# A change to a kernel

A Trainium2 kernel in raw Bass. Each change is traced through the code before it is run; then its result is given, and at the end why.

## The inputs

From the reference program:

~~~python
kernel_name = 'mk_adj_preln_d2_adj_256_64c5e9'
_drawn_inputs = setup_inputs
def setup_inputs(seed: int = 0):
    np.random.seed(seed)
    _w = jnp.asarray
    def _rec_inputs():
        import jax
        import jax.numpy as jnp
        _gk = jax.random.key(seed)
        x = -0.0002928 + 1 * jax.random.normal(jax.random.fold_in(_gk, 1), (8, 2048, 256), jnp.float32)
        _w = (1.0 + jnp.arange(2048, dtype=jnp.float32)) ** -0.5
        _w = _w / _w.mean()
        _pij = jnp.clip(0.00195312 * _w[:, None] * _w[None, :], 0.0, 1.0)
        _a = jax.random.uniform(jax.random.fold_in(_gk, 2), (8, 2048, 2048)) < _pij
        adj = _a.astype(jnp.int32)
        return x, adj
    x, adj = _rec_inputs()
    def _L0_gnn_setup():
        import jax, jax.numpy as jnp
        import numpy as np
        NEG_INF = -1000000000.0
        LEAKY_SLOPE = 0.2
        key = jax.random.key(seed)
        k1, k2, k3, k4, k5 = jax.random.split(key, 5)
        B, N, F_in, F_out = (8, 2048, 256, 256)
        x = jax.random.normal(k1, (B, N, F_in), dtype=jnp.float32)
        adj = jax.random.randint(k2, (B, N, N), 0, 2, dtype=jnp.int32)
        W = jax.random.normal(k3, (F_out, F_in), dtype=jnp.float32) * 0.05
        a_src = jax.random.normal(k4, (F_out,), dtype=jnp.float32) * 0.05
        a_dst = jax.random.normal(k5, (F_out,), dtype=jnp.float32) * 0.05
        return {'x': x, 'adj': adj, 'W': W, 'a_src': a_src, 'a_dst': a_dst}
    _L0_gnn_all = _L0_gnn_setup()
    _L0_gnn_in = {k: v for k, v in _L0_gnn_all.items() if k in ('W', 'a_src', 'a_dst', )}
    del _L0_gnn_all
    def _L1_gnn_setup():
        import jax, jax.numpy as jnp
        import numpy as np
        NEG_INF = -9000000000000000.0
        ALPHA = 0.2
        key = jax.random.key(seed)
        k1, k2, k3, k4 = jax.random.split(key, 4)
        B, N, C_IN, C_OUT, H = (8, 2048, 256, 256, 4)
        node_feats = jax.random.normal(k1, (B, N, C_IN), dtype=jnp.float32)
        adj_matrix = jax.random.randint(k2, (B, N, N), 0, 2, dtype=jnp.int32)
        eye = jnp.eye(N, dtype=jnp.int32)[None]
        adj_matrix = jnp.maximum(adj_matrix, eye)
        W = jax.random.normal(k3, (C_OUT, C_IN), dtype=jnp.float32) * (1.414 / np.sqrt(C_IN))
        b = jnp.zeros((C_OUT,), dtype=jnp.float32)
        a = jax.random.normal(k4, (H, 2 * (C_OUT // H)), dtype=jnp.float32) * 0.1
        return {'node_feats': node_feats, 'adj_matrix': adj_matrix, 'W': W, 'b': b, 'a': a}
    _L1_gnn_all = _L1_gnn_setup()
    _L1_gnn_in = {k: v for k, v in _L1_gnn_all.items() if k in ('W', 'b', 'a', )}
    del _L1_gnn_all
    return {
        "x": x,
        "adj": adj,
        "L0_gnn_W": _L0_gnn_in["W"],
        "L0_gnn_a_src": _L0_gnn_in["a_src"],
        "L0_gnn_a_dst": _L0_gnn_in["a_dst"],
        "L1_gnn_W": _L1_gnn_in["W"],
        "L1_gnn_b": _L1_gnn_in["b"],
        "L1_gnn_a": _L1_gnn_in["a"],
    }
def setup_inputs(seed=0):
    import zlib
    import numpy as np
    out = dict(_drawn_inputs(seed))
    spreads = {'L1_gnn_b': (0.0, 0.1)}
    factors = {}
    for name, (base, spread) in spreads.items():
        noise = np.random.default_rng([zlib.crc32(name.encode()), seed]).standard_normal(out[name].shape)
        drawn = base * np.exp(spread * noise) if base else spread * noise
        out[name] = jnp.asarray(drawn.astype(out[name].dtype))
    for name, factor in factors.items():
        out[name] = (out[name] * factor).astype(out[name].dtype)
    return out
~~~

## The kernel

This version passes the check below. Parts that the changes do not touch are left out, as marked.

~~~python
import concourse.bass as bass
from concourse import mybir
from contextlib import ExitStack
def gat_two_layers(nc: bass.Bass, x_in: bass.AP, adj: bass.AP, W0: bass.AP, a0_src: bass.AP, a0_dst: bass.AP,
                   W1: bass.AP, b1: bass.AP, a1: bass.AP, out: bass.AP):
    fp32, bf16, fp16 = mybir.dt.float32, mybir.dt.bfloat16, mybir.dt.float16
    u8, i8, u32, fp8 = mybir.dt.uint8, mybir.dt.int8, mybir.dt.uint32, mybir.dt.float8e4
    ALU, ACT, AX = mybir.AluOpType, mybir.ActivationFunctionType, mybir.AxisListType
    B, N, F = x_in.shape
    P = 128
    KC = F // P
    NJ = N // P
    CH = 4
    NC = NJ // CH
    CI = CH * P
    H = a1.shape[0]
# ... lines 17 to 23 left out
    JG = 4
    G = NJ // JG
    HG = H * G
# ... lines 27 to 31 left out
    CF = C + 1
    NS, NN = 3 * CF, 2 * CF
    ROWS = CH
    LOW = 2.0 ** 11
    LEAKY = 0.2
# ... lines 37 to 42 stand in the diff
        events = []
        for h in range(H):
            last = h == H - 1
# ... lines 46 to 61 stand in the diff
        return vec, [i for i in range(HG) if i not in vec]
    def vector_order(kind, events):
        work = [e for e in events if e[0] in ("A", "G", "X1")]
        own = compared(kind)[0]
        out_order = []
        for i, e in enumerate(work):
            nxt = work[i + 1] if i + 1 < len(work) else None
            if e[0] == "A":
                if nxt and nxt[0] == "G" and G * nxt[1] + nxt[2] not in own:
                    out_order += [("N", nxt[1], nxt[2]), e, ("S", nxt[1], nxt[2])]
                else:
                    out_order += [e]
            elif e[0] == "X1":
# ... lines 75 to 86 left out
    with ctx:
        def sb(name, shape, dt=fp32):
            return ctx.enter_context(nc.sbuf_tensor(name, shape, dt))
# ... lines 90 to 96 left out
        AT_NUMS = AT_NUMA + CH * (F + 1) * 4
# ... lines 98 to 111 left out
        split = part(AT_NUMS, CH * H * CF * 4, fp32).rearrange("p (j e) -> p j e", e=CF)
        squares = part(AT_NUMS, KC * F * 4, fp32).rearrange("p (k f) -> p k f", k=KC)
        assert AT_C + 2 * CH * F * 4 <= AT_NUMS
        assert 2 * CI <= E1 * 4
        c0 = sb("c0", [P, JG // 2, 2 * CI], u8)
        mask = sb("mask", [P, MSLOTS, NJ // 2, 2 * CI], u8)
        xb = sb("xb", [P, XSLOTS, CH, F])
        S0 = sb("S0", [P, NJ, E0])
        Sw = sb("Sw", [P, NJ, H, 3, CF], bf16)
        Sv = sb("Sv", [P, NJ, H, 2, CF], fp16)
        Rb = sb("Rb", [P, H + 1, CI])
        adj_rows = sb("adj_rows", [P, ROWS, N], fp8)
        WT = [sb("WT0", [P, KC, E0]), sb("WT1", [P, KC, E1])]
        a_cols = sb("a_cols", [P, KC, 2 + 2 * H])
# ... lines 126 to 132 stand in the diff
        stats = sb("stats", [P, 3, CH, 6])
        mv = sb("mv", [P, 3, CH, 2])
# ... lines 135 to 145 left out
        scale = sb("scale", [P, H])
# ... lines 147 to 149 left out
        dd = [sb("dd0", [P, NJ, 1]), sb("dd1", [P, NJ, H])]
        ss = [sb("ss0", [P, NJ, 1]), sb("ss1", [P, NJ, H])]
# ... lines 152 to 163 stand in the diff
        S_AT = ((0, 0), (0, NS), (1, 0), (2, 0))
        N_AT = ((1, NS), (1, NS + NN), (2, NS), (2, NS + NN))
        def sums(kind, h):
            return accA if kind == "B" and h % 2 == 0 else accB
        names = """w_loaded consts prep_t prep_e bound setup x_loaded0 x_loaded1 x_loaded2 x_loaded3 adj0 adj1 adj2 adj3
            mask_in0 mask_in1 mask_in2 mask_in3
            stats_done0 stats_done1 mv_ready0 mv_ready1 ve_ready0 ve_ready1 rstd_ready0 rstd_ready1
            norm_ready0 norm_ready1 y_ready yt_turned yt_ready feat_done feat_moved0 feat_moved1
# ... lines 172 to 182 stand in the diff
            if L == 0:
                return S0[:, :, F + col:F + col + 1]
            return S1.rearrange("p j (h e) -> p j h e", h=H)[:, :, :, C + col]
        def layer_index(ph, L):
            return 2 * ph if L == 0 else 2 * ph - 1
        def compares_before(kind, n):
            if kind == "B":
                first = NC * (B - 1)
# ... lines 191 to 217 stand in the diff
        def wait_alone(eng, s, value):
            wait(eng, s, value)
            eng.sem_inc(S["passed"], 1)
        def phases_written_out(eng, features, steps, first_chunk):
            features("A", 0)
            first_chunk()
            steps("A", STEP_A_FIRST, 0, 0)
            for c in range(1, NC):
                steps("A", STEP_A, 0, c)
            steps("A", STEP_A_END, 0, NC - 1)
            for ph in range(1, B):
                features("AB", ph)
                for c in range(NC):
                    steps("AB", STEP_AB if ph < B - 1 or c < NC - 2 else STEP_AB_NO_LOAD, ph, c)
            features("B", B)
            for c in range(NC):
                steps("B", STEP_B, B, c)
# ... lines 235 to 237 left out
            steps("A", STEP_A_FIRST, 0, 0)
            with eng.Fori(1, NC) as c:
                steps("A", STEP_A, 0, c)
            steps("A", STEP_A_END, 0, NC - 1)
# ... lines 242 to 244 left out
                    steps("AB", STEP_AB, ph, c)
                steps("AB", STEP_AB, ph, NC - 1)
            features("AB", B - 1)
            with eng.Fori(0, NC - 2) as c:
                steps("AB", STEP_AB, B - 1, c)
            steps("AB", STEP_AB_NO_LOAD, B - 1, NC - 2)
            steps("AB", STEP_AB_NO_LOAD, B - 1, NC - 1)
            features("B", B)
            with eng.Fori(0, NC) as c:
                steps("B", STEP_B, B, c)
        block = ctx.enter_context(nc.Block())
        @block.sync
        def _(sp):
            def load_x(m, t):
                return sp.dma_start(xb[:, m % XSLOTS, :, :].rearrange("p (t w) f -> p t (w f)", w=2),
                                    x_rows[m, :, :, :]).then_inc(x_loaded[t], 16)
            def turn_mask(q):
                for r in range(CH):
                    sp.wait_ge(adj_loaded[r], 16 * q + 16)
                    sp.dma_start_transpose(mask[:, q % MSLOTS, :, :].bitcast(bf16)[:, :, r * P:(r + 1) * P],
                                           adj_rows[:, r, :].bitcast(bf16)).then_inc(mask_in[r], 16)
            x_rows = x_in.rearrange("b (c t p w) f -> (b c) p t (w f)", t=CH // 2, p=P, w=2)
            out_rows = out.rearrange("b (c t p w) f -> (b c) p t (w f)", t=CH // 2, p=P, w=2)
            for L, Wd in enumerate((W0, W1)):
                sp.dma_start(Wn[:, L, :, :], Wd.rearrange("(k p) f -> p k f", p=P)).then_inc(S["w_loaded"], 16)
            sp.wait_ge(S["consts"], 1)
            with nc.allow_non_contiguous_dma("small vectors, once"):
                for col, a in enumerate((a0_dst, a0_src)):
                    sp.dma_start(a_cols[:, :, col], a.rearrange("(k p) -> p k", p=P)).then_inc(S["w_loaded"], 16)
                sp.dma_start(b_col[:, :], b1.rearrange("(k p) -> p k", p=P)).then_inc(S["w_loaded"], 16)
                for h in range(H):
                    p0, k = h * C % P, h * C // P
                    for which in range(2):
                        sp.dma_start(a_cols[p0:p0 + C, k, 2 + 2 * h + which],
                                     a1[h, (1 - which) * C:(2 - which) * C]).then_inc(S["w_loaded"], 16)
            sp.dma_start(bias[:, :].rearrange("p (h e) -> p h e", h=H)[:, :, 0:C],
                         b1.rearrange("(h c) -> h c", h=H).partition_broadcast(P)).then_inc(S["w_loaded"], 16)
            for m in range(XSLOTS):
                if m >= NC:
                    sp.wait_ge(x_loaded[m - NC], 16)
                load_x(m, m % NC)
            for q in range(MSLOTS):
                turn_mask(q)
            def store(m):
# ... lines 289 to 305 stand in the diff
            def load_adj(q, r):
                wait(pool, mask_in[r], 16 * q)
# ... lines 308 to 311 left out
            pool.memset(a_cols[:, :, :], 0.0).then_inc(S["consts"], 1)
            for r in range(ROWS):
                load_adj(0, r)
            pool.memset(half[:, :], 0.5)
# ... lines 316 to 329 stand in the diff
            pool.tensor_tensor(scale[:, :], scale_inv[:, :], minus_one[:, 0:H], ALU.pow).then_inc(S["bound"], 1)
            def norm(L, n, slot, place):
# ... lines 332 to 340 left out
                pool.tensor_tensor(rstd[:, L, place, :], var_eps[:, slot, :], minus_half[:, :], ALU.pow)\
                    .then_inc(rstd_ready, 1)
                pool.wait_ge(rstd_ready, n + 1)
                pool.tensor_tensor(shift[:, L, place, :], rstd[:, L, place, :], neg_mean[:, slot, :], ALU.mult)\
                    .then_inc(norm_ready, 1)
            def features(kind, ph):
                if kind == "A":
# ... lines 348 to 350 left out
                if kind == "AB":
                    for t in range(NC):
                        norm(0, NC * ph + t, t % 2, t)
# ... lines 354 to 360 stand in the diff
                def raw_of(t):
                    return S1[:, CH * t:CH * t + CH, :].rearrange("p j (h e) -> p (j h) e", h=H)[:, :, 0:CF]
# ... lines 363 to 366 left out
                for t in range(NC):
                    wait_alone(pool, S["s_made"], NC * (ph - 1) + (t + 1))
                    vs = v[1][:, CH * t:CH * t + CH, :].rearrange("p j h -> p (j h)").unsqueeze(2)
                    pool.tensor_tensor(raw_of(t), raw_of(t), vs.to_broadcast([P, CH * H, CF]), ALU.mult)\
# ... lines 371 to 419 left out
        def _(act):
            act.sem_inc(S["a_moved"], 1)
            act.sem_inc(S["b_moved"], 1)
            for L in range(2):
                for k in range(KC):
# ... lines 425 to 427 left out
                    if L == 0:
                        nc.scalar.activation(WT[0][:, k, 0:F], src, ACT.Copy).then_inc(S["prep_e"], 1)
                    else:
                        nc.scalar.activation(WT[1][:, k, :].rearrange("p (h e) -> p h e", h=H)[:, :, 0:C],
                                             src.rearrange("p (h c) -> p h c", h=H), ACT.Copy)\
                            .then_inc(S["prep_e"], 1)
                    act.wait_ge(S["prep_t"], i + 2)
                    if L == 0:
                        nc.scalar.activation(WT[0][:, k, F:F + 2], accA[:, 1, 0:2], ACT.Copy)\
                            .then_inc(S["prep_e"], 1)
                    else:
                        nc.scalar.activation(WT[1][:, k, :].rearrange("p (h e) -> p h e", h=H)[:, :, C:C + 2],
                                             accA[:, 1, 0:2 * H].rearrange("p (h e) -> p h e", h=H), ACT.Copy)\
                            .then_inc(S["prep_e"], 1)
            act.wait_ge(S["prep_t"], 4 * KC + 1)
# ... lines 443 to 451 stand in the diff
                wait_alone(act, S[f"norm_ready{L}"], NC * (ph - L) + (t + 1 + L))
                for k in ks:
                    nc.scalar.activation(y[:, s, k, :], xb[:, (NC * (ph - L) + t) % XSLOTS, k, :], ACT.Relu,
                                         bias=shift[:, L, t, k:k + 1], scale=rstd[:, L, t, k:k + 1])\
                        .then_inc(S["y_ready"], 1)
            def features(kind, ph):
                def move_yt(L, t):
                    f, s = NC * layer_index(ph, L) + t, t % 2
                    act.wait_ge(S["yt_turned"], f + 1)
                    wait(act, S["feat_done"], CH * (f - 1))
                    for k in range(KC):
                        nc.scalar.activation(yT[:, s, k, :], accA[:, k, :], ACT.Copy,
                                             accum_out=ysum[:, L, k, t:t + 1]).then_inc(S["yt_ready"], 1)
                def move_features(t, ks):
                    for k in ks:
                        act.wait_ge(S["feat_done"], CH * (NC * layer_index(ph, 0) + t) + (k + 1))
                        nc.scalar.activation(S0[:, CH * t + k, :], accA[:, 2 + k % 2, 0:E0], ACT.Copy)\
                            .then_inc(S["feat_moved0"], 1)
                def exps(L):
                    i = layer_index(ph, L)
                    act.wait_ge(S["chain"], 4 * i + 4)
                    nc.scalar.activation(v[L][:, :, :], dd[L][:, :, :], ACT.Exp, scale=LEAKY)\
                        .then_inc(S["exp_ready"], 1)
# ... lines 475 to 485 stand in the diff
                    js = slice(CH * t, CH * t + CH)
                    nc.scalar.activation(S0[:, js, F:F + 1], v[0][:, js, :], ACT.Copy).then_inc(S["hv_ready"], 1)
                def low(t):
                    act.wait_ge(S["n_rest"], NC * (ph - 1) + (t + 1))
                    nc.scalar.activation(Sv[:, CH * t:CH * t + CH, :, 1, :].rearrange("p j h e -> p (j h) e"),
# ... lines 491 to 497 stand in the diff
                    norm(ph, 1, 1)
                    for t in range(1, NC):
# ... lines 500 to 502 left out
                        elif kind == "AB":
                            norm(ph, 0, 0)
                if kind == "A":
# ... lines 506 to 513 stand in the diff
                both = kind == "AB"
                move_yt(0, 0)
                norm(ph, 0, 1)
                if both:
                    exps(1)
# ... lines 519 to 526 stand in the diff
                    move_features(t, [1])
# ... lines 528 to 540 stand in the diff
                        low(NC - 2)
# ... lines 542 to 554 stand in the diff
                        last = nc.scalar.activation(cmp[:, slot, jj // 2, of_pair(jj % 2, 0, CI)], Rb[:, h, :], ACT.Sign,
                                                    bias=w[1][:, JG * g + jj, h:h + 1], scale=-1.0)
                    last.then_inc(S["c_ready"], 1)
                mine = compared(kind)[1]
                before = compares_before(kind, n)
                first_of = [min(i for i in mine if i // G == h) for h in range(H)]
                ahead, nxt = {}, mine[0] + 1
                for e in events:
                    if e[0] == "G":
                        i = G * e[1] + e[2]
                        upto = min(i + (LEAD - 1 if i < G else LEAD), HG - 1)
                        ahead[i] = [i2 for i2 in range(nxt, upto + 1) if i2 in mine]
                        nxt = max(nxt, upto + 1)
# ... lines 568 to 588 stand in the diff
                        act.wait_ge(S["tile_free"], NJ * n + (RING + NJ))
                        act.wait_ge(S["x1_ready"], n + 1)
                        nc.scalar.activation(numA[:, :, :], accA[:, :, 0:F + 1], ACT.Copy)\
                            .then_inc(S["a_moved"], 1)
                    elif e[0] == "X1" and isinstance(c, int) and c == NC - 1:
                        if kind != "A":
                            act.wait_ge(S["n_ready"], HG * (n - NC) + (NR + HG))
                        norm(ph + 1, 1, 0)
                    elif e[0] == "EB":
                        h = e[1]
                        acc = sums(kind, h)
                        act.wait_ge(S["bits_free"], HG * (n - NC) + (BRING + G * h + G))
# ... lines 601 to 604 left out
                        nc.scalar.activation(numN.rearrange("p (b k) e -> p b (k e)", b=2),
                                             acc[:, 1:3, NS:NS + 2 * NN], ACT.Copy).then_inc(S["b_moved"], 1)
            phases(act, features, steps)
        @block.tensor
        def _(pe):
            pe.wait_ge(S["consts"], 3)
            pe.wait_ge(S["w_loaded"], 16 * (6 + 2 * H))
            for L in range(2):
                acols = a_cols[:, :, 0:2] if L == 0 else a_cols[:, :, 2:2 + 2 * H]
                na = 2 * HEADS[L]
                for k in range(KC):
                    i = 2 * (KC * L + k)
                    wait(pe, S["prep_e"], i)
                    for o in range(KC):
                        last = nc.tensor.transpose(accA[:, 0, o * P:(o + 1) * P],
                                                   Wn[:, L, o, k * P:(k + 1) * P], ident[:, :])
# ... lines 621 to 625 left out
            for o in range(KC):
                last = nc.tensor.matmul(accA[:, 2, 0:2 * H], b_col[:, o:o + 1].to_broadcast([P, P]),
# ... lines 628 to 630 left out
            for o in range(KC):
                last = nc.tensor.transpose(accA[:, 3, o * P:(o + 1) * P],
# ... lines 633 to 644 stand in the diff
                    wait(pe, S["yt_ready"], 2 * f)
                    for k in range(CH):
                        pe.wait_ge(S["y_ready"], CH * f + (k + 1))
                        for kc in range(KC):
                            last = nc.tensor.transpose(accA[:, kc, k * P:(k + 1) * P],
                                                       y[:, s, k, kc * P:(kc + 1) * P], ident[:, :])
                    last.then_inc(S["yt_turned"], 1)
                def feats(L, t):
                    f, s = NC * layer_index(ph, L) + t, t % 2
                    pe.wait_ge(S["yt_ready"], 2 * f + 2)
                    for k in range(CH):
                        if L == 0 and kind == "AB" and CH * t + k < 2:
# ... lines 657 to 663 left out
                def turn_max(L):
                    i, m = layer_index(ph, L), misc_before_layer(kind, ph, L)
                    pe.wait_ge(S["chain"], 4 * i + 1)
                    wait(pe, S["misc_used"], m)
                    for h in range(HEADS[L]):
                        last = nc.tensor.transpose(misc_ps[:, h * P:(h + 1) * P],
                                                   d_part[L][:, h:h + 1].to_broadcast([P, P]), ident[:, :])
                    last.then_inc(S["misc_done"], 1)
                def mean(L):
                    i, m = layer_index(ph, L), misc_before_layer(kind, ph, L)
                    pe.wait_ge(S["chain"], 4 * i + 2)
                    pe.wait_ge(S["misc_used"], m + 1)
                    for kc in range(KC):
# ... lines 677 to 686 stand in the diff
                    for t in range(NC):
                        if t + 1 < NC:
                            turn_y(1, t + 1)
                        feats(1, t)
# ... lines 691 to 697 stand in the diff
                if both:
                    turn_max(1)
                turn_y(0, 1)
                if both:
                    mean(1)
                feats(0, 0)
# ... lines 704 to 721 stand in the diff
                        if j == 0:
# ... lines 723 to 726 left out
                        pe.wait_ge(S["tile_ready"], NJ * n + (j + 1))
                        for k in range(CH):
                            last = nc.tensor.matmul(accA[:, k, 0:F + 1], tiles[:, j % RING, k * P:(k + 1) * P],
                                                    S0[:, j, 0:F + 1], start=j == 0, stop=j == NJ - 1)
                        last.then_inc(S["tile_free"], 1)
                    elif e[0] == "G":
# ... lines 733 to 737 left out
                        if g == 0:
                            pe.wait_ge(S["b_moved"], H * (n - NC) + (h if kind == "B" else h + 1))
                        wait_alone(pe, S["bits_ready"], HG * (n - NC) + (G * h + g + 1))
                        for jj in range(JG):
                            j = JG * g + jj
                            for k in range(CH):
                                bank, col = S_AT[k]
                                nc.tensor.matmul(acc[:, bank, col:col + NS],
                                                 bits[:, g % BRING, 1, jj // 2, of_pair(jj % 2, k * P, P)],
                                                 Sw[:, j, h, :, :].rearrange("p a e -> p (a e)"),
                                                 start=j == 0 and col == 0, stop=j == NJ - 1, skip_group_check=True)
                            for k in range(CH):
                                bank, col = N_AT[k]
                                last = nc.tensor.matmul(acc[:, bank, col:col + NN],
                                                        bits[:, g % BRING, 0, jj // 2, of_pair(jj % 2, k * P, P)],
# ... lines 753 to 764 stand in the diff
            dve.sem_inc(S["tile_free"], RING)
# ... lines 766 to 791 left out
            def features(kind, ph):
# ... lines 793 to 801 left out
                def maxima(L):
                    first = NC * layer_index(ph, L)
# ... lines 804 to 806 left out
                    dve.wait_ge(S["yt_ready"], 2 * (first + NC))
                    if L == 0 and kind == "AB":
                        dve.wait_ge(S["misc_done"], misc_before_layer(kind, ph, 1) + 2)
                    nc.vector.tensor_reduce(ysums[:, :], ysum[:, L, :, :], AX.X, ALU.add).then_inc(S["chain"], 1)
                def shifted(L):
                    i, m, nh = layer_index(ph, L), misc_before_layer(kind, ph, L), HEADS[L]
                    dve.wait_ge(S["misc_done"], m + 1)
                    nc.vector.tensor_reduce(d_max[L][:, :], misc_ps[:, 0:nh * P].rearrange("p (h n) -> p h n", h=nh),
                                            AX.X, ALU.max).then_inc(S["misc_used"], 1)
                    dve.wait_ge(S["misc_used"], m + 1)
                    dmax_b = d_max[L][:, :].unsqueeze(1).to_broadcast([P, NJ, nh])
                    nc.vector.tensor_tensor(dd[L][:, :, :], heads_view(L, 0), dmax_b, ALU.subtract)
                    nc.vector.tensor_tensor(ss[L][:, :, :], heads_view(L, 1), dmax_b, ALU.add).then_inc(S["chain"], 1)
# ... lines 820 to 824 left out
                def mean(L):
                    m = misc_before_layer(kind, ph, L)
                    dve.wait_ge(S["misc_done"], m + 2)
                    if L == 0:
                        nc.vector.tensor_scalar(mean_h[0][:, :], misc_ps[:, 0:E0], 1.0 / N, None, ALU.mult)\
                            .then_inc(S["misc_used"], 1)
                    else:
                        nc.vector.scalar_tensor_tensor(out=mean_h[1][:, :], in0=misc_ps[:, 0:E1], scalar=1.0 / N,
                                                       in1=bias[:, :], op0=ALU.mult, op1=ALU.add)\
                            .then_inc(S["misc_used"], 1)
                def split_features(t, halves=(0, 1)):
# ... lines 836 to 839 left out
                    if 0 in halves:
                        if t == 0:
                            dve.wait_ge(S["ones_ready"], ph)
                            dve.wait_ge(S["exp_ready"], 4 * ph)
# ... lines 844 to 850 left out
                        nc.vector.tensor_copy(parts[:, :, 0, :], split).then_inc(S["s_chain"], 1)
# ... lines 852 to 854 left out
                    if 1 in halves:
                        dve.wait_ge(S["s_chain"], 3 * i + 2)
                        nc.vector.tensor_copy(parts[:, :, 1, :], split).then_inc(S["s_chain"], 1)
# ... lines 858 to 866 left out
                both = kind == "AB"
# ... lines 868 to 894 left out
                if kind != "B":
# ... lines 896 to 898 left out
                    if both:
                        split_features(NC - 1, [1])
                        high(NC - 1)
                    wait_alone(dve, S["misc_used"], misc_before_layer(kind, ph, 0) + 3)
            def steps(kind, events, ph, c):
                n = ph * NC + c
                vec, act_ = compared(kind)
                before = compares_before(kind, n)
                for e in vector_order(kind, events):
# ... lines 908 to 914 stand in the diff
                            dve.wait_ge(S["tile_free"], NJ * n + (j + 2))
                        nc.vector.scalar_tensor_tensor(out=tiles[:, j % RING, :], in0=Rb[:, H, :],
                                                       scalar=w[0][:, j, :], in1=mask[:, n % MSLOTS, j // 2, of_pair(j % 2, 0, CI)],
                                                       op0=ALU.max, op1=ALU.mult).then_inc(S["tile_ready"], 1)
                        continue
                    if e[0] == "MEAN":
                        for k in range(CH):
                            xk = xb[:, (n + NC) % XSLOTS, k, :].rearrange("p (h c) -> p h c", h=H)
# ... lines 923 to 927 left out
                    if e[0] == "X1":
# ... lines 929 to 952 left out
                        mean_variance(1, n1, 2, n1 + 1)
# ... lines 954 to 960 stand in the diff
                        last.then_inc(S["c0_ready"], 1)
# ... lines 962 to 964 left out
                    chunk_mask = mask[:, (n - NC) % MSLOTS, JG // 2 * g:JG // 2 * (g + 1), :].bitcast(u32)
                    n_bits, s_bits = bits[:, slot, 0, :, :].bitcast(u32), bits[:, slot, 1, :, :].bitcast(u32)
                    i = G * h + g
                    if e[0] == "N":
                        if i in vec:
                            dve.wait_ge(S["c0_ready"], before[0] + (vec.index(i) + 1))
                            src = c0[:, :, :]
                        else:
                            dve.wait_ge(S["c_ready"], before[1] + (act_.index(i) + 1))
# ... lines 974 to 997 left out
~~~

## The check

Each version is built for the chip and then run in the instruction-level simulator with its race detector on. The run must end, and the outputs must be finite and agree with the reference within bounds. A version can fail by a data race, a semaphore race, a deadlock, NaN or inf, wrong values, a read of memory that it has not written, or a refusal by the build. The simulator fills memory that was never written with NaN and refuses most reads of bytes that still belong to an earlier tile.

## Change 1, to the kernel above

~~~diff
--- before.py
+++ after.py
@@ -37,6 +37,7 @@
     EPS = 1e-5
     TINY = 1.2e-38
     CHUNKS = B * NC
+    UNITS = P // NJ
     XSLOTS = 2 * NC
     MSLOTS = NC + 2
     def order(do_a, do_b, do_l):
@@ -46,16 +47,14 @@
             a = [("A", G * h + i) for i in range(G)] if do_a else [None] * G
             g = [("G", h, i) for i in range(G)] if do_b else [None] * G
             load = [("L", 2, h)] if do_l else []
-            r = [("R", h)] if do_b else []
-            ra = [("R", H)] if do_a and last else []
             ea = [("EA",)] if do_a and last else []
             x1 = [("X1", 0)] if do_a and do_b and last else []
             eb = [("EB", h)] if do_b else []
             if not last:
-                events += [a[0], a[1], g[0], g[1], a[2]] + load + [g[2], a[3]] + r + [g[3]] + eb
+                events += [a[0], a[1], g[0], g[1], a[2]] + load + [g[2], a[3], g[3]] + eb
             else:
-                events += [a[0], a[1], a[2], a[3]] + ea + [g[0]] + ra + [g[1]] + load
-                events += [g[2]] + r + [g[3]] + x1 + eb
+                events += [a[0], a[1], a[2], a[3]] + ea + [g[0], g[1]] + load
+                events += [g[2], g[3]] + x1 + eb
         return [e for e in events if e]
     def compared(kind):
         vec = {"A": [], "AB": AB_GROUPS, "B": B_GROUPS}[kind]
@@ -126,7 +125,6 @@
         b_col = sb("b_col", [P, KC])
         bias = sb("bias", [P, E1])
         ident = sb("ident", [P, P])
-        identb = sb("identb", [P, P], bf16)
         mean_h = [sb("mean_h0", [P, E0]), sb("mean_h1", [P, E1])]
         ysum = sb("ysum", [P, 2, KC, NC])
         ysums = sb("ysums", [P, KC])
@@ -152,12 +150,13 @@
         w = [sb("w0", [P, NJ, 1]), sb("w1", [P, NJ, H])]
         v = [sb("v0", [P, NJ, 1]), sb("v1", [P, NJ, H])]
         wv = sb("wv", [P, NJ, H])
-        R = sb("R", [P, NJ, H + 1])
+        R = sb("R", [P, UNITS, NJ])
+        R_rows = sb("R_rows", [UNITS * NJ, P])
         Rs = sb("Rs", [P, NJ, H])
-        R_now = sb("R_now", [P, CH, H + 1])
         alone = sb("alone", [P, NC, CH])
         denA = sb("denA", [P, CH])
         denB = sb("denB", [P, CH])
+        R_dram = nc.dram_tensor("R_dram", [B, UNITS, N], fp32, kind="Internal").ap()
         accA = pb("accA", [P, CH, 512])
         accB = pb("accB", [P, 3, 512])
         misc_ps = pb("misc_ps", [P, 512])
@@ -172,11 +171,12 @@
             chain exp_ready scaled hv_ready ones_ready s_made s_chain n_made n_high n_rest sw_ready sv_ready
             misc_done misc_used tile_ready tile_free c_ready c0_ready n_ready bits_ready bits_free
             a_moved a_den a_rec a_sum x1_ready mean_added b_moved b_sum b_den x2_ready
-            out_done r_now passed""".split()
+            out_done rows_out rb_in0 rb_in1 rb_in2 rb_in3 rb_in4 passed""".split()
         S = {n: sem(n) for n in names}
         x_loaded = [S[f"x_loaded{t}"] for t in range(NC)]
         adj_loaded = [S[f"adj{r}"] for r in range(ROWS)]
         mask_in = [S[f"mask_in{r}"] for r in range(ROWS)]
+        rb_in = [S[f"rb_in{u}"] for u in range(H + 1)]
         def of_pair(w, first, count):
             return slice(2 * first + w, 2 * (first + count), 2)
         def heads_view(L, col):
@@ -191,27 +191,14 @@
                 return [len(ab) * first + len(b) * (n - (NC + first))
                         for ab, b in zip(compared("AB"), compared("B"))]
             return [len(ab) * (n - NC) for ab in compared("AB")]
-        def misc_before(kind, ph):
-            first = 3 + NC
-            each = 3 + (2 + H) + (H + 1) * NC
-            return 0 if kind == "A" else each * ph + (first - each)
         def misc_before_layer(kind, ph, L):
-            return misc_before(kind, ph) + (2 + H if L == 0 and kind != "A" else 0)
-        def misc_before_step(kind, ph, c):
             if kind == "A":
-                return 3 + c
-            if kind == "B":
-                return misc_before(kind, ph) + (2 + H) + H * c
-            return misc_before(kind, ph) + (5 + H) + (H + 1) * c
-        def r_now_before(kind, ph):
-            return 0 if kind == "A" else (NC + 2) * ph + (NC + 1 - (NC + 2))
-        def rb_for(kind, ph, c, unit):
-            if kind == "A":
-                return 3 + c
-            if kind == "B":
-                return misc_before(kind, ph) + H * c + (3 + unit)
-            place = {H: H - 1, H - 1: H}.get(unit, unit)
-            return misc_before(kind, ph) + (H + 1) * c + (5 + place)
+                return 0
+            return 6 * ph - 3 + (3 if L == 0 else 0)
+        def compared_before(kind, n, h):
+            own, theirs = [sum(i < G * h + G for i in part_) for part_ in compared(kind)[::-1]]
+            before = compares_before(kind, n)
+            return before[1] + own, before[0] + theirs
         def wait(eng, s, value):
             if not isinstance(value, int) or value > 0:
                 eng.wait_ge(s, value)
@@ -289,17 +276,47 @@
                 sp.wait_ge(S["x2_ready"], H * m + (H + 1))
                 sp.dma_start(out_rows[m, :, :, :],
                              xb[:, m % XSLOTS, :, :].rearrange("p (t w) f -> p t (w f)", w=2)).then_inc(S["out_done"], 16)
-                wait_alone(sp, S["out_done"], 16 * m + 16)
-            with sp.Fori(0, B - 2) as b:
-                for t in range(NC):
-                    store(NC * b + t)
-                    load_x(NC * b + (t + XSLOTS), t)
-                    turn_mask(NC * b + (t + MSLOTS))
-            with sp.Fori(NC * (B - 2), CHUNKS - MSLOTS) as m:
-                store(m)
-                turn_mask(m + MSLOTS)
-            with sp.Fori(CHUNKS - MSLOTS, CHUNKS) as m:
-                store(m)
+                sp.wait_ge(S["out_done"], 16 * m + 16)
+            def store_rows(kind, ph, L):
+                i, units = layer_index(ph, L), slice(H, H + 1) if L == 0 else slice(0, H)
+                sp.wait_ge(S["misc_used"], misc_before_layer(kind, ph, L) + 3)
+                sp.dma_start(R_dram[ph - L, units, :].rearrange("u (j p) -> (u j) p", p=P),
+                             R_rows[units.start * NJ:units.stop * NJ, :]).then_inc(S["rows_out"], 16)
+                sp.wait_ge(S["rows_out"], 16 * i + 16)
+            def load_rb(b, c, u):
+                sp.dma_start(Rb[:, u, :], R_dram[b, u, c * CI:(c + 1) * CI].partition_broadcast(P)).then_inc(rb_in[u], 16)
+            def step(kind, ph, c):
+                n = NC * ph + c
+                if kind != "A" and c + 1 < NC:
+                    for h in range(H):
+                        on_act, on_dve = compared_before(kind, n, h)
+                        sp.wait_ge(S["c_ready"], on_act)
+                        sp.wait_ge(S["c0_ready"], on_dve)
+                        load_rb(ph - 1, c + 1, h)
+                        if h == H - 2 and kind != "B":
+                            sp.wait_ge(S["tile_ready"], NJ * n + NJ)
+                            load_rb(ph, c + 1, H)
+                elif c + 1 < NC:
+                    sp.wait_ge(S["tile_ready"], NJ * n + NJ)
+                    load_rb(ph, c + 1, H)
+                m = n - NC
+                if kind != "A":
+                    store(m)
+                    if m + XSLOTS < CHUNKS:
+                        load_x(m + XSLOTS, c)
+                    if m + MSLOTS < CHUNKS:
+                        turn_mask(m + MSLOTS)
+            for ph in range(B + 1):
+                kind = "A" if ph == 0 else "AB" if ph < B else "B"
+                if kind != "A":
+                    store_rows(kind, ph, 1)
+                    for h in range(H):
+                        load_rb(ph - 1, 0, h)
+                if kind != "B":
+                    store_rows(kind, ph, 0)
+                    load_rb(ph, 0, H)
+                for c in range(NC):
+                    step(kind, ph, c)
         @block.gpsimd
         def _(pool):
             adj_view = adj.rearrange("b (q t p w) n -> (b q) t w p n", t=CH // 2, p=P, w=2)
@@ -316,14 +333,10 @@
             pool.memset(minus_half[:, :], -0.5)
             pool.memset(minus_one[:, :], -1.0)
             pool.memset(R[:, :, :], 0.0)
-            for t in (ident, identb):
-                last = pool.memset(t[:, :], 0.0)
-            last.then_inc(S["consts"], 1)
+            pool.memset(ident[:, :], 0.0).then_inc(S["consts"], 1)
             pool.wait_ge(S["consts"], 2)
-            for t in (ident, identb):
-                last = pool.affine_select(out=t[:, :], in_=t[:, :], compare_op=ALU.not_equal, fill=1.0, base=0,
-                                          pattern=[[-1, P]], channel_multiplier=1)
-            last.then_inc(S["consts"], 1)
+            pool.affine_select(out=ident[:, :], in_=ident[:, :], compare_op=ALU.not_equal, fill=1.0, base=0,
+                               pattern=[[-1, P]], channel_multiplier=1).then_inc(S["consts"], 1)
             pool.wait_ge(S["bound"], 1)
             pool.tensor_tensor(w_norm[:, :], w_norm[:, :], half[:, 0:KC], ALU.pow).then_inc(S["bound"], 1)
             pool.wait_ge(S["bound"], 4)
@@ -354,7 +367,7 @@
                 wait_alone(pool, S["exp_ready"], 4 * ph)
                 pool.tensor_tensor(v[1][:, :, :], v[1][:, :, :],
                                    scale[:, :].unsqueeze(1).to_broadcast([P, NJ, H]), ALU.mult)
-                pool.tensor_tensor(Rs[:, :, :], R[:, :, 0:H],
+                pool.tensor_tensor(Rs[:, :, :], R[:, 0:H, :].rearrange("p u j -> p j u"),
                                    scale_inv[:, :].unsqueeze(1).to_broadcast([P, NJ, H]), ALU.mult)\
                     .then_inc(S["scaled"], 1)
                 wait_alone(pool, S["scaled"], ph)
@@ -443,9 +456,11 @@
             nc.scalar.activation(bias[:, :].rearrange("p (h e) -> p h e", h=H)[:, :, C:C + 2],
                                  accA[:, 2, 0:2 * H].rearrange("p (h e) -> p h e", h=H), ACT.Copy)\
                 .then_inc(S["prep_e"], 1)
-            def move_rb(misc, unit):
-                act.wait_ge(S["misc_done"], misc + 1)
-                nc.scalar.activation(Rb[:, unit, :], misc_ps[:, :], ACT.Copy).then_inc(S["misc_used"], 1)
+            def move_rows(kind, ph, L):
+                i = layer_index(ph, L)
+                act.wait_ge(S["misc_done"], misc_before_layer(kind, ph, L) + 3)
+                wait(act, S["rows_out"], 16 * i)
+                nc.scalar.activation(R_rows[:, :], misc_ps[:, 0:P], ACT.Copy).then_inc(S["misc_used"], 1)
             def norm(ph, L, t, ks=range(CH)):
                 f, s = NC * layer_index(ph, L) + t, t % 2
                 wait(act, S["yt_turned"], f - 1)
@@ -475,11 +490,9 @@
                     if L == 1:
                         nc.scalar.activation(wv[:, :, :], dd[1][:, :, :], ACT.Exp)
                     nc.scalar.activation(w[L][:, :, :], dd[L][:, :, :], ACT.Exp, scale=1 - LEAKY)
-                    col = slice(H, H + 1) if L == 0 else slice(0, H)
-                    nc.scalar.activation(R[:, :, col], ss[L][:, :, :], ACT.Exp, scale=-(1 - LEAKY))\
-                        .then_inc(S["exp_ready"], 1)
-                    act.wait_ge(S["exp_ready"], 2 * i + 2)
-                    nc.scalar.activation(R_now[:, :, col], R[:, 0:CH, col], ACT.Copy).then_inc(S["r_now"], 1)
+                    units = slice(H, H + 1) if L == 0 else slice(0, H)
+                    nc.scalar.activation(R[:, units, :].rearrange("p u j -> p j u"), ss[L][:, :, :], ACT.Exp,
+                                         scale=-(1 - LEAKY)).then_inc(S["exp_ready"], 1)
                 def scale_features(t):
                     for j in range(CH * t, CH * t + CH):
                         nc.scalar.activation(S0[:, j, 0:F], S0[:, j, 0:F], ACT.Copy, scale=v[0][:, j, :])
@@ -491,7 +504,6 @@
                                          S1[:, CH * t:CH * t + CH, :]
                                          .rearrange("p j (h e) -> p (j h) e", h=H)[:, :, 0:CF],
                                          ACT.Copy, scale=LOW).then_inc(S["sv_ready"], 1)
-                m1, m0 = misc_before_layer(kind, ph, 1) + 2, misc_before_layer(kind, ph, 0) + 2
                 if kind != "A":
                     move_yt(1, 0)
                     wait(act, S["x1_ready"], NC * ph + 1)
@@ -506,8 +518,7 @@
                     norm(ph, 0, 0)
                 if kind == "B":
                     exps(1)
-                    for unit in range(H):
-                        move_rb(m1 + unit, unit)
+                    move_rows(kind, ph, 1)
                     for t in range(NC):
                         low(t)
                     return
@@ -519,8 +530,8 @@
                 for t in range(NC):
                     if t + 1 < NC:
                         move_yt(0, t + 1)
-                    if both and t in (1, 2):
-                        move_rb(m1 + (2 * t - 2), 2 * t - 2)
+                    if both and t == 1:
+                        move_rows(kind, ph, 1)
                     move_features(t, [0])
                     if t + 2 < NC:
                         norm(ph, 0, t + 2, [0, 1])
@@ -528,13 +539,11 @@
                     if t + 2 < NC:
                         norm(ph, 0, t + 2, [2, 3])
                     move_features(t, [2, 3])
-                    if both and t in (1, 2):
-                        move_rb(m1 + (2 * t - 1), 2 * t - 1)
                     if both and t >= 2:
                         low(t - 2)
                 exps(0)
                 scale_features(0)
-                move_rb(m0, H)
+                move_rows(kind, ph, 0)
                 for t in range(1, NC):
                     scale_features(t)
                     if both and t == 1:
@@ -542,13 +551,11 @@
                         low(NC - 1)
             def steps(kind, events, ph, c):
                 n = ph * NC + c
-                misc = misc_before_step(kind, ph, c)
-                first_r = True
                 def compare(i):
                     h, g, place = i // G, i % G, mine.index(i)
                     slot = place % CRING
                     if first_of[h] == i:
-                        act.wait_ge(S["misc_used"], rb_for(kind, ph, c, h))
+                        act.wait_ge(rb_in[h], 16 * (n - NC) + 16)
                     used = mine[place - CRING] if place >= CRING else mine[place - CRING] - HG
                     act.wait_ge(S["n_ready"], HG * (n - NC) + (NR + used + 1))
                     for jj in range(JG):
@@ -568,21 +575,7 @@
                 if kind != "A":
                     compare(mine[0])
                 for e in events:
-                    if e[0] == "R":
-                        if first_r:
-                            R_chunks = R[:, :, :].rearrange("p (c k) u -> p c k u", k=CH)
-                            nc.scalar.activation(R_now[:, :, :], R_chunks[:, (c + 1) % NC, :, :],
-                                                 ACT.Copy).then_inc(S["r_now"], 1)
-                            first_r = False
-                        if e[1] == H:
-                            act.wait_ge(S["tile_ready"], NJ * n + NJ)
-                        else:
-                            own, theirs = [sum(i < G * e[1] + G for i in part_) for part_ in compared(kind)[::-1]]
-                            act.wait_ge(S["c_ready"], before[1] + own)
-                            act.wait_ge(S["c0_ready"], before[0] + theirs)
-                        move_rb(misc, e[1])
-                        misc = misc + 1
-                    elif e[0] == "G":
+                    if e[0] == "G":
                         for i in ahead[G * e[1] + e[2]]:
                             compare(i)
                     elif e[0] == "EA":
@@ -633,12 +626,6 @@
                                            f_bound[:, o:o + 1].to_broadcast([P, P]), ident[:, :])
             last.then_inc(S["prep_t"], 1)
             pe.wait_ge(S["prep_e"], 4 * KC + 1)
-            def turn_r(misc, unit):
-                wait(pe, S["misc_used"], misc)
-                for k in range(CH):
-                    last = nc.tensor.transpose(misc_ps[:, k * P:(k + 1) * P],
-                                               R_now[:, k, unit:unit + 1].to_broadcast([P, P]), ident[:, :])
-                last.then_inc(S["misc_done"], 1)
             def features(kind, ph):
                 def turn_y(L, t):
                     f, s = NC * layer_index(ph, L) + t, t % 2
@@ -677,10 +664,11 @@
                         last = nc.tensor.matmul(misc_ps[:, 0:COLS[L]], ysums[:, kc:kc + 1].to_broadcast([P, P]),
                                                 WT[L][:, kc, :], start=kc == 0, stop=kc == KC - 1)
                     last.then_inc(S["misc_done"], 1)
-                def first_r(L, units):
-                    pe.wait_ge(S["r_now"], r_now_before(kind, ph) + (1 if L == 1 or kind == "A" else 2))
-                    for unit in units:
-                        turn_r(misc_before_layer(kind, ph, L) + (2 + (unit if L == 1 else 0)), unit)
+                def turn_rows(L):
+                    pe.wait_ge(S["exp_ready"], 2 * layer_index(ph, L) + 2)
+                    pe.wait_ge(S["misc_used"], misc_before_layer(kind, ph, L) + 2)
+                    nc.tensor.transpose(misc_ps[:, 0:P], R[:, :, :].rearrange("p u j -> p (u j)"), ident[:, :])\
+                        .then_inc(S["misc_done"], 1)
                 if kind != "A":
                     pe.wait_ge(S["a_moved"], ph * NC + 1)
                     turn_y(1, 0)
@@ -691,7 +679,7 @@
                 if kind == "B":
                     turn_max(1)
                     mean(1)
-                    first_r(1, range(H))
+                    turn_rows(1)
                     return
                 both = kind == "AB"
                 turn_y(0, 0)
@@ -704,18 +692,14 @@
                 for t in range(1, NC):
                     if t + 1 < NC:
                         turn_y(0, t + 1)
-                    if both and t in (1, 2):
-                        first_r(1, [2 * t - 2])
+                    if both and t == 1:
+                        turn_rows(1)
                     feats(0, t)
-                    if both and t in (1, 2):
-                        first_r(1, [2 * t - 1])
                 turn_max(0)
                 mean(0)
-                first_r(0, (H,))
+                turn_rows(0)
             def steps(kind, events, ph, c):
                 n = ph * NC + c
-                misc = misc_before_step(kind, ph, c)
-                first_r = True
                 for e in events:
                     if e[0] == "A":
                         j = e[1]
@@ -753,12 +737,6 @@
                                                         Sv[:, j, h, :, :].rearrange("p a e -> p (a e)"),
                                                         start=False, stop=j == NJ - 1, skip_group_check=True)
                         last.then_inc(S["bits_free"], 1)
-                    elif e[0] == "R":
-                        if first_r:
-                            pe.wait_ge(S["r_now"], r_now_before(kind, ph) + c + (3 if kind == "AB" else 2))
-                            first_r = False
-                        turn_r(misc, e[1])
-                        misc = misc + 1
             phases(pe, features, steps)
         @block.vector
         def _(dve):
@@ -908,7 +886,7 @@
                     if e[0] == "A":
                         j = e[1]
                         if j == 0:
-                            dve.wait_ge(S["misc_used"], rb_for(kind, ph, c, H if kind != "A" else 0))
+                            dve.wait_ge(rb_in[H], 16 * n + 16)
                             for r in range(ROWS):
                                 dve.wait_ge(mask_in[r], 16 * n + 16)
                         if j % 2 == 0:
@@ -954,7 +932,7 @@
                         continue
                     if e[0] == "C0":
                         h, g = e[1:]
-                        dve.wait_ge(S["misc_used"], rb_for(kind, ph, c, h))
+                        dve.wait_ge(rb_in[h], 16 * (n - NC) + 16)
                         for jj in range(JG):
                             last = nc.vector.tensor_scalar(c0[:, jj // 2, of_pair(jj % 2, 0, CI)], Rb[:, h, :],
                                                            w[1][:, JG * g + jj, h:h + 1], 255.0, ALU.is_gt, ALU.mult)
~~~

### Trace

1. The hunks. Constants: P=128, N=2048, NJ=16, NC=4, CI=512, H=4, G=4, B=8, CHUNKS=32, XSLOTS=8, MSLOTS=6, UNITS=8.
- `order` drops the "R" events.
- `identb` and `R_now` go. `R` becomes [128,8,16]; new `R_rows` [128,128] and `R_dram` [8,8,2048].
- Semaphore `r_now` goes; `rows_out` and `rb_in0..4` come.
- `misc_before_layer` is rewritten; `compared_before` is new.
- SP is unrolled, with `store_rows`, `load_rb`, `step`; `store` uses a plain wait.
- Pool: one `ident`; `Rs` reads a rearranged `R`.
- ACT: `move_rows` replaces `move_rb`; `compare` waits on `rb_in[h]`.
- PE: `turn_rows`, one transpose into `misc_ps[:, 0:128]`.
- DVE: "A" and "C0" wait on `rb_in`.

2. Misc counts. Each layer now uses `misc_ps` three times: max, mean, rows. Phase 0 takes 0..2. Phase 1: L=1 at 6-3=3, L=0 at 6. Phase 2: L=1 at 9. Phase 8 ("B"): L=1 at 45 = 3+6·7. `turn_rows` waits `misc_used` m+2 (DVE `shifted`, `mean`); `move_rows` waits `misc_done` m+3; the next `turn_max` waits `misc_used` m+3. DVE's closing `wait_alone(... misc_before_layer(kind, ph, 0) + 3)` is met by `move_rows(…, 0)`. Increments alternate strictly between PE and the consumer, and the numbers agree.

3. Shapes and contents. `R` flattens to [128, (u j)=128]; the transpose gives row u·16+j, column p. Units 0..3 are rows 0:64, unit 4 rows 64:80. DRAM "u (j p) -> (u j) p" merges because the u stride 2048 = 16·128. So `R_dram[b,u,j·128+p] = R[p,u,j]`, and columns c·512.. hold k·128+p for j=4c+k, the layout the old `turn_r` produced. Both fp32, no cast on the SP queue. Units 5..7 hold the `pool.memset(R, 0.0)` zeros; PE is ordered after it by `consts` 3. Only stored rows are loaded back: `load_rb(ph-1, ·, h)` follows `store_rows(…, 1)` into `R_dram[ph-1]`, with `sp.wait_ge(rows_out, 16*i+16)` between.

4. `rows_out`. i = `layer_index`: phase 0 L0 is 0; phase 1 L1 is 1, L0 is 2; phase 8 L1 is 15. SP stores in that order, one in flight. Can `move_rows` overwrite `R_rows` under a store? `wait(act, rows_out, 16*i)` covers store i-1.

5. `R` between ACT and PE. `turn_rows(L)` reads all of `R` after `exp_ready` 2i+2, the `R` write of layer i. Can `exps(0)` write unit 4 while `turn_rows(1)` reads? ACT waits on `misc_done` m+3 in `move_rows(…,1)` at t==1, before `exps(0)`. Likewise `move_rows(…,0)` precedes the next `exps(1)`. The removed `act.wait_ge(exp_ready, 2i+2)` guarded the `R_now` copy only; later ACT readers of `v[0]` now get its cover through `move_rows`, or read `v`, whose increment is the earlier one; lines 475 to 485 are only partly printed.

6. `rb_in` counts. `rb_in[4]`: one load per chunk n of phases 0..7; DVE waits 16n+16 (n=0: 16; n=4: 80, the fifth load). `rb_in[h]`: one per chunk from n=4; the wait is 16(n-4)+16. The load for c+1 comes after `c_ready`/`c0_ready` from `compared_before`, whose sums equal the removed ACT waits. The h order is rising, so the waits are monotone. `tile_ready ≥ 16n+16` guards `Rb[:,4]` within a phase.

7. The first loads of a phase carry no such wait. Can `load_rb(ph-1, 0, h)` overtake the compares of step NC·ph-1? It follows `misc_used` m+3 from ACT. ACT in its last step waited `b_moved`-side on `bits_free` for h=3, which follows PE matmuls, `bits_ready`, and DVE's N steps that waited `c_ready`/`c0_ready`. SP's own `store(m)` of that step also waited `x2_ready`. For `load_rb(ph, 0, 4)`: ACT's "EA" waited `tile_free ≥ 16n+RING+16`, after PE waited `tile_ready` 16n+16. Both chains close the overwrite.

8. Deadlock: SP now blocks in more places. Step n (kind AB) waits, for c<3, for the compares of step n, then runs `store(m)` with m=n-4, which waits `x2_ready ≥ 4m+5`. The B work at step n is chunk n-4, so that wait is met at the end of step n or shortly into n+1. Does that work need anything SP issues later? For c<3 all `Rb` loads for n+1 are issued before `store`. For c=3 the loads for n+1 come after `store(m)` and need features of ph+1. If `x2_ready` for the last head of chunk m were raised only inside step n+1 after an `rb_in` wait, SP would hang. The offset H+1 suggests one initial increment plus four per chunk (4m+5 = 1+4(m+1)). The lines raising `x2_ready` are left out.

9. What the printed lines say about step 8. In the old code features of phase ph+1 need x chunks: layer 0 of batch ph+1 reads slots (4(ph+1)+t)%8, loaded by `load_x(m+8)` after `store(m)`, m=4(ph-1)+t. So the old kernel already needed `store` of the c=3 chunk before `mean_variance`/`norm(0,3)` of features ph+1 end, hence before steps of ph+1. `x2_ready` for that chunk therefore arrives no later than within features ph+1. Could it come after `move_rows(…,1)`? That needs from SP `rows_out` 16i, store i-1, issued in phase ph, and the layer 0 x chunks that `load_x` brings after `store(m)`. `move_rows(…,0)` needs `rows_out` 16i from `store_rows(…,1)`, issued after `store(m)`, which depends on no later SP action. No cycle forms from printed lines.

10. Masks. `turn_mask(q=m+6)` is issued in step n=m+4, so q=n+2; DVE needs mask n+1 at step n+1, issued in step n-1. In phase 0 the six prologue masks cover n=0..5; q=6 is issued in step 4. The prologue `turn_mask` waits on `adj_loaded`, fed by Pool's `load_adj`, which waits `mask_in[r] ≥ 16q`. Is Pool's load for q=4,5 tied to step events of phase 0 that need `rb_in[4]`? Events carry `("L", 2, h)`: step c loads adj chunk n+2. Then adj for q=2..5 would be loaded during steps 0..3 of phase 0. The prologue `for q in range(MSLOTS): turn_mask(q)` stands unchanged before the new phase loop, so SP must pass `sp.wait_ge(adj_loaded[r], 16*5+16)` before `store_rows("A",0,0)` and `load_rb(0,0,4)`.

11. Following step 10. Pool's printed prologue has only `for r in range(ROWS): load_adj(0, r)`; `first_chunk()` follows features. `STEP_A_FIRST`, `STEP_A`, `STEP_A_END` are left out, as are Pool's steps. `STEP_AB_NO_LOAD` for ph=7, c≥2 confirms the lead: step n loads chunk n+2, last n=29 loads 31. For phase 0, are Pool's loads gated by other engines? `load_adj` shows only the `mask_in` wait in print. Pool's "A" steps handle loads and possibly the `norm` after X1 (line 953 `mean_variance(1, n1, 2, n1+1)` feeds Pool's `norm` per chunk, awaited as `norm_ready1`). That per-chunk norm needs DVE's X1, which needs the "A" tiles, which need `rb_in4`. Phase 0 runs `STEP_A_FIRST` at c=0, `STEP_A` at c=1..3, then an end. If Pool's norm for chunk 0 sits in step 1, the load of chunk 5 in step 3 lies behind it. Pool is a single in-order queue.

12. Weighing. Chunk 5's adjacency is loaded at step n=3 of phase 0, and the layer-1 norm wait `NC*(ph-L)+(t+1+L)` shows Pool produces one norm per chunk after X1. Pool then waits for DVE's chunk-0 statistics before loading adj 5; DVE waits `rb_in4 ≥ 16`; SP issues that load only after `turn_mask(5)`. The printed ordering on SP makes this cycle certain on every schedule if Pool's steps interleave so; those lines are left out, and Pool could defer its phase-0 norms. Steps 2 to 7 found no race or value fault. Forecast: a deadlock in phase 0.

Verdict before the run: it deadlocks (chance of passing: 42 in 100).

### Result

The version failed with a data race.

~~~text
RaceCondition: Single-core race (core 0)
READ(v0) without proper synchronization with prior op WRITE(v0) which is Activation instruction #50, but this READ is only synchronized with Activation instructions through #49.
Prior Instruction I-5457 : ACT Activation wait:S[chain]>=4 out=[dt.float32@v0_set:[[16, 128], [1, 16]]] in=[dt.float32@dd0_set:[[16, 128], [1, 16]], 0, 0.2, 0] func=ActivationFunctionType.Exp  update:S[exp_ready]++1
Current Instruction I-5460 : ACT Activation out=[dt.float32@S0_set:[[4128, 128], [1, 256]]] in=[dt.float32@S0_set:[[4128, 128], [1, 256]], 0, dt.float32@v0_set:[[16, 128], [1, 1]], 0] func=ActivationFunctionType.Copy 
~~~

## Trying a fix

The message names two ACT instructions. I-5457, Activation #50, is the `Exp` in `exps(0)` that writes `v0` and increments `exp_ready`. I-5460 is the `Copy` in `scale_features` that reads `v0` as its scale, synchronised only through #49. In `exps` the change removed `act.wait_ge(S["exp_ready"], 2 * i + 2)` together with the `R_now` copy. That wait had also covered the call `scale_features(0)`, which follows `exps(0)` directly. The new `move_rows(kind, ph, 0)` comes after that call, too late for it. A repair has to make ACT wait for its own exponentials, both increments of layer 0, before the first scaling. ACT's later readers of `w[1]` stay covered by `rb_in`, which follows `turn_rows`. The wait therefore belongs only between `exps(0)` and `scale_features(0)`.

~~~diff
--- before.py
+++ after.py
@@ -543,4 +543,5 @@
                         low(t - 2)
                 exps(0)
+                act.wait_ge(S["exp_ready"], 2 * layer_index(ph, 0) + 2)
                 scale_features(0)
                 move_rows(kind, ph, 0)
~~~

Each layer adds two to `exp_ready`, so `2 * layer_index(ph, 0) + 2` is reached by instructions already ahead of the wait in ACT's queue. It closes the race without a new cross-engine dependency. The race may have hidden the deadlock suspected in step 12: SP must pass `turn_mask(5)` before it can load `Rb[:, 4]`, and Pool's loads for that mask may lie behind DVE work. The left-out Pool lines decide this, so the risk is substantial. Chance of passing: 50 in 100.

The patched version deadlocked.

~~~text
DeadlockException: Deadlock detected!
simulate(): machine quiescent with 40 timeline(s) still parked — deadlock:
  Core 0: DVE waits for SP, SP waits for PL, PL waits for DVE.
  The program has branches, so an instruction said to be still to come may never run.
  Core 0: DVE is stuck at I-12413 (EventSemaphore, just before kernel.py:895): rb_in4 (Sem171) is 0 and must be >= 16. SP I-130 (DMACopy, kernel.py:287) would add 16, but come
~~~

### A second try, on top of the first

The race on `v0` is gone, so the first cause held; a deadlock that it hid now shows. In the message, DVE needs `rb_in4` at 16 and has 0; SP's I-130 would add 16. SP waits for Pool, Pool for DVE; the text is cut after "but come". The change put the first `load_rb(ph, 0, H)` behind the prologue, where SP must pass `turn_mask(5)`. With adjacency loaded two chunks ahead, as step 10 infers, Pool issues that load in phase 0, likely behind a norm that needs DVE's tiles. SP has to load `Rb` before it waits for those masks. Turning mask 0 first, mask 1 after the first `Rb` load and mask n + 2 in step n continues the schedule of later phases, where m + MSLOTS is also n + 2.

~~~diff
--- before.py
+++ after.py
@@ -271,6 +271,5 @@
                     sp.wait_ge(x_loaded[m - NC], 16)
                 load_x(m, m % NC)
-            for q in range(MSLOTS):
-                turn_mask(q)
+            turn_mask(0)
             def store(m):
                 sp.wait_ge(S["x2_ready"], H * m + (H + 1))
@@ -301,4 +300,6 @@
                     load_rb(ph, c + 1, H)
                 m = n - NC
+                if kind == "A":
+                    turn_mask(n + 2)
                 if kind != "A":
                     store(m)
@@ -316,4 +317,6 @@
                     store_rows(kind, ph, 0)
                     load_rb(ph, 0, H)
+                    if kind == "A":
+                        turn_mask(1)
                 for c in range(NC):
                     step(kind, ph, c)
~~~

Masks 0, 1 and 2 to 5 are still turned once each and in order, so `mask_in` counts hold and step 4 continues with mask 6. Mask n + 1 is turned before DVE needs it, and for c<3 each `Rb` load for the next chunk precedes the wait for adjacency n + 2. The risk lies in left-out Pool lines, should they load further ahead, and in later phases, where the x2 order and the first `Rb` loads have not yet been run. Chance of passing: 72 in 100.

The patched version passed the check.

The pass confirms both repairs together: the first alone deadlocked, the second was not run without the first, and the patched version was not run on a chip. They cure both faults and keep the change, giving up the early turning of masks 1 to 5. Try 1's "both increments" asks more than the `v[0]` read needs: the first, 2i + 1, covers it. Its "only between" is false too: the end of `exps` would serve. Try 2's norm in Pool was a guess at left-out lines.

## Why change 1 failed

Program order on ScalarE does not order a read after a write: an increment orders nothing until someone waits on it. The first message reports such a case: the read of `v0` is synchronised only through Activation #49, and #50 wrote it. The deleted wait had protected the read.

The second fault follows another rule: a queue that waits in order must not put a load behind a wait whose fulfilment needs that load. Before the change, `Rb` came through PE and ScalarE, so the prologue could block SP without holding it back.

The Trainium skill, "VectorE: DVE Perf Modes", warns that a same-engine read-after-write without a semaphore can be stale, a ScalarE accumulator output used as the next `scale` included. In that case the reader is the next instruction; here two exponentials stand between the write of `v[0]` and the read, and no chip run shows whether it would be stale.

The trace in hindsight. Step 5 visited the race and closed it wrongly. Its claim that later readers of `v[0]` get cover "through `move_rows`" fails on the printed order `exps(0)`, `scale_features(0)`, `move_rows(kind, ph, 0)`. The alternative "whose increment is the earlier one" treats an increment as an order, though no ACT wait on it remained before that read. The step called lines partly printed, but all of `exps` and `scale_features` is printed.

Steps 10 to 12 forecast a deadlock from the prologue `turn_mask` loop. The run after the first patch bore that out: DVE, SP and Pool waited in a ring over `rb_in4`. Which Pool instruction closes the ring stays unprinted, so the norm named in steps 11 and 12 is not confirmed. The patched version takes masks 1 to 5 out of the prologue and passes. The forecast of a failing run held, but a race decidable from print came first, and step 12's "Steps 2 to 7 found no race" inherits step 5's error.

To carry over. When a change deletes a block that holds a same-engine semaphore wait, list every access that the waited count covers, then check that each later access that depends on one of them, a `scale` pointer operand included, still follows a wait or an explicit drain that covers it, directly or through another engine. When it moves a load to another queue, check that no earlier wait in that queue depends on that load.
